# A change to a kernel

A Trainium2 kernel in raw Bass. Each change is traced through the code before it is run; then its result is given, and at the end why.

## The inputs

The reference program's inputs, by name, type and shape:

~~~text
L0_attn_x: float32 [1, 2048, 128]
L0_attn_Wq: float32 [128, 1024]
L0_attn_bq: float32 [1024]
L0_attn_Wk: float32 [128, 1024]
L0_attn_bk: float32 [1024]
L0_attn_Wv: float32 [128, 1024]
L0_attn_bv: float32 [1024]
L0_attn_Wo: float32 [1024, 128]
L0_attn_bo: float32 [128]
L0_ffn_ln1_w: float32 [128]
L0_ffn_ln2_w: float32 [128]
L0_ffn_Wq: float32 [128, 128]
L0_ffn_bq: float32 [128]
L0_ffn_Wk: float32 [128, 32]
L0_ffn_bk: float32 [32]
L0_ffn_Wv: float32 [128, 32]
L0_ffn_bv: float32 [32]
L0_ffn_qn_w: float32 [8]
L0_ffn_kn_w: float32 [8]
L0_ffn_Wg: float32 [8, 8]
L0_ffn_bg: float32 [8]
L0_ffn_Wo: float32 [128, 128]
L0_ffn_bo: float32 [128]
L0_ffn_Wr: float32 [128, 8]
L0_ffn_br: float32 [8]
L0_ffn_W1: float32 [8, 128, 512]
L0_ffn_b1: float32 [8, 512]
L0_ffn_W2: float32 [8, 256, 128]
L0_ffn_b2: float32 [8, 128]
L1_attn_norm_w: float32 [128]
L1_attn_in_proj_w: float32 [772, 128]
L1_attn_conv_w: float32 [256, 4]
L1_attn_conv_b: float32 [256]
L1_attn_A_log: float32 [4]
L1_attn_D: float32 [4]
L1_attn_dt_bias: float32 [4]
L1_attn_out_proj_w: float32 [128, 256]
L1_ffn_w1_w: float32 [512, 128]
L1_ffn_w1_s: float32 [512]
L1_ffn_w2_w: float32 [512, 128]
L1_ffn_w2_s: float32 [512]
L1_ffn_h1_w: float32 [512, 512]
L1_ffn_h1_s: float32 [512]
L1_ffn_h2_w: float32 [512, 512]
L1_ffn_h2_s: float32 [512]
L1_ffn_w3_w: float32 [128, 512]
L1_ffn_w3_s: float32 [128]
~~~

## The kernel

This version passes the check below. Parts that the changes do not touch are left out, as marked.

~~~python
from contextlib import ExitStack
import numpy as np
import concourse.bass as bass
import concourse.mybir as mybir
F32 = mybir.dt.float32
F32R = mybir.dt.float32r
I32, U32 = mybir.dt.int32, mybir.dt.uint32
BF16 = mybir.dt.bfloat16
ALU = mybir.AluOpType
ACT = mybir.ActivationFunctionType
X_AXIS = mybir.AxisListType.X
P = 128
T = 2048
D = 128
NT = T // P
TB = 512
NB = T // TB
TPB = TB // P
HEADS, HD = 16, 64
NC = 32
CHUNK = 64
HC = HEADS * HD // P
NQ, NKV, QD = 16, 4, 8
REP = NQ // NKV
QKV_W = NQ * QD + 2 * NKV * QD
E, HID = 8, 256
# ... lines 27 to 33 left out
BIG = 1e30
# ... lines 35 to 38 left out
SBUFS, PBUFS = 3, 6
class Steps:
    def __init__(self, eng, sem):
        self.eng, self.sem, self.n = eng, sem, 0
    def mark(self, instruction):
        instruction.then_inc(self.sem, 1)
        self.n += 1
        return self.n
    def settle(self):
        self.eng.wait_ge(self.sem, self.n)
    def alone(self, instruction):
        self.mark(instruction)
        self.settle()
# ... lines 52 to 58 left out
def along(ap, n):
    return ap.unsqueeze(1).broadcast_to([ap.shape[0], n] + list(ap.shape[1:]))
def build(nc, io, out):
    ctx = ExitStack()
    with ctx:
        def sb(name, cols, dt=F32, rows=P):
            return ctx.enter_context(nc.sbuf_tensor(name, [rows, cols], dt))
        def sem(name):
            return ctx.enter_context(nc.semaphore(name))
        res = sb("res", NT * D)[:, :].rearrange("p (i d) -> p i d", i=NT)
# ... lines 69 to 72 left out
        with ExitStack() as first_names:
            xn, xnT, row, r1, r2, r3 = (first_names.enter_context(nc.sbuf_tensor(name, [P, cols], F32))
                                    for name, cols in sizes)
        xnr, xnTr, rowr, r1r, r2r, r3r = (sb(name + "r", cols, F32R) for name, cols in sizes)
        xn = xn[:, :].rearrange("p (i d) -> p i d", i=NT)
        xnT = xnT[:, :]
        ident = consts[:, 0:P]
        tri = consts[:, P:2 * P]
# ... lines 81 to 85 left out
        bo_bc = small[:, 128:256]
        bo0_bc = small[:, 256:384]
# ... lines 88 to 112 left out
        cmask = row[:, 904:936]
# ... lines 114 to 139 left out
        wk0 = r3[:, s0:s0 + 1024]
        wv0 = r3[:, s0 + 1024:s0 + 2048]
# ... lines 142 to 149 left out
        summT = r3[:, s1:s1 + NC]
# ... lines 151 to 153 left out
        smx = r3[:, s1 + 64:s1 + 96].rearrange("p (b h) -> p b h", b=2)
        ssm_ = r3[:, s1 + 96:s1 + 128].rearrange("p (b h) -> p b h", b=2)
# ... lines 156 to 174 left out
        tiles, ends, lead, off = (r3[:, m0 + 1024 + 8 * k:m0 + 1032 + 8 * k] for k in range(4))
# ... lines 176 to 187 left out
        first_i, thr, tile_no, modulo = mcon[:, 0:128], mcon[:, 128:144], mcon[:, 144:168], mcon[:, 168:169]
        ones8 = mcon[:, 172:180]
# ... lines 190 to 219 left out
        PAD = KW - 1
# ... lines 221 to 243 left out
        fc = [r3[:, k0 + 512:k0 + 1024], r3[:, k0 + 1024:k0 + 1536], xnT[:, 1024:1536], xnT[:, 1536:2048]]
# ... lines 245 to 261 left out
        ps = ctx.enter_context(nc.psum_tensor("ps", [P, 8, 512], F32))
        vw_rows = nc.dram_tensor("summary_value_rows", (HEADS * NC, D), F32, kind="Internal").ap()
        hbuf = nc.dram_tensor("rows_by_expert", (SLOTS * P, D), F32, kind="Internal").ap()
        b1_rows = nc.dram_tensor("bias_rows", (E, 2 * HID), F32, kind="Internal").ap()
        ybuf = nc.dram_tensor("expert_rows", (SLOTS * P, D), F32, kind="Internal").ap()
# ... lines 267 to 270 left out
        s_wrest = sem("gate_router_weights_loaded")
# ... lines 272 to 284 left out
        s_xnTc = sem("xnT_copied")
# ... lines 286 to 297 left out
        s_summ = sem("chunk_means_ready")
        s_kbd = sem("summary_kv_placed")
        s_vwr = sem("summary_values_in_dram")
        s_vws = sem("summary_values_compact")
        s_msk = sem("diagonals_masked")
        s_og = sem("gated")
        s_wsm = sem("gate_and_router_weights_scaled")
        s_h2 = sem("h2_ready")
        s_sm = sem("summary_softmax_steps")
        s_rden = sem("sums_inverted")
        s_shift = sem("score_bound_ready")
        s_mf = sem("shared_bank_filled")
        s_mr = sem("shared_bank_read")
        s_sub = sem("summary_shifted")
        s_ex = sem("summary_exponentials")
        s_pr = sem("summary_probabilities")
        s_qk = sem("score_pairs")
# ... lines 315 to 398 left out
        def key_tiles(qb):
            diag, full = list(range(TPB * qb + 1, TPB * qb + TPB)), list(range(TPB * qb))
            head = [TPB * qb]
            while diag:
# ... lines 403 to 405 left out
        BLOCKS = [(g, qb, kt, max(0, kt - TPB * qb) * P) for qb in range(NB) for g in range(NKV)
                  for kt in key_tiles(qb)]
        STEPS = len(BLOCKS)
        of_round = lambda g, qb: [k for k, blk in enumerate(BLOCKS) if blk[:2] == (g, qb)]
        LAG = 2
        PAIRED = [(a, qb) for qb in range(NB) for a in range(NKV // 2)]
        FIRST = {(a, qb): of_round(2 * a, qb)[0] for a, qb in PAIRED}
        LAST = {(a, qb): of_round(2 * a + 1, qb)[-1] for a, qb in PAIRED}
        BEGIN = [of_round(0, qb)[0] for qb in range(NB)]
# ... lines 415 to 440 stand in the diff
            return [(what, b) for what in ("D0", "D1", "C", "B")]
        def late(b):
            return [(what, b) for what in ("z0", "z1", "c0", "c1")]
        PROJ = ([("XS", 0)] + early(0) + late(0)[:2] + [("XS", 1)] + late(0)[2:3] + early(1) + [("XS", 2)] + late(0)[3:]
                + early(2) + [("XS", 3)] + late(1)[:2] + early(3) + late(1)[2:] + [("T", 0)] + late(2) + [("T", 1)]
# ... lines 446 to 457 left out
        def summ_chunks(m):
            return (m + 1) * NC // NB
# ... lines 460 to 470 left out
        for unit in FFN_PE:
            FFN_BANKS[unit] = []
            for part in range(2 if unit[0] == "UP" else 1):
                bank = 4 + turn % 4
                FFN_BANKS[unit].append((bank, holder.get(bank)))
                holder[bank] = unit + (part,)
                turn += 1
        def ffn_bank(what, b, o, part=0):
            return FFN_BANKS[what, b, o][part][0]
        def group_tiles(g):
            return range(GROUP * g, min(GROUP * g + GROUP, SLOTS))
        def group_cols(g):
            return slice(GROUP * P * g, P * group_tiles(g).stop)
        res_flat = res.rearrange("p i d -> p (i d)")
# ... lines 485 to 488 left out
        def _(sp):
            for q in range(4):
                sp.dma_start(res[:, 4 * q:4 * q + 4, :],
# ... lines 492 to 500 left out
            sp.dma_start(wk0, io["a_Wk"]).then_inc(s_w0, 16)
            sp.dma_start(wv0, io["a_Wv"]).then_inc(s_w0, 16)
# ... lines 503 to 505 left out
            sp.dma_start(cmask, io["cmask"]).then_inc(s_w0, 16)
            sp.dma_start(bo0_bc, io["a_bo"].broadcast_to([P, D])).then_inc(s_w0, 16)
            sp.wait_ge(s_pad, 1)
            for h in range(NQ):
                sp.dma_start(wg[QD * h:QD * h + QD, QD * h:QD * h + QD], io["f_Wg"]).then_inc(s_wrest, 16)
            for dst, name in ((wo, "f_Wo"), (wr, "f_Wr"), (ln2, "f_ln2"), (bgc, "f_bgc")):
                sp.dma_start(dst, io[name]).then_inc(s_wrest, 16)
            for dst, name, n in ((bo_bc, "f_bo", D), (br_bc, "f_br", E), (rank, "rank", E)):
                sp.dma_start(dst, io[name].broadcast_to([P, n])).then_inc(s_wrest, 16)
            sp.wait_ge(s_blank, 1)
            sp.dma_start(hbuf.rearrange("(t p) d -> p t d", p=P), along(blank, SLOTS)).then_inc(s_blanked, 16)
# ... lines 517 to 526 left out
            sp.wait_ge(s_mr, aux_index["VW", 0] + 1)
# ... lines 528 to 545 left out
            sp.wait_ge(s_mr, aux_index["QUERIES", (NB - 1, NKV - 1)] + 1)
            sp.dma_start(w1, io["f_W1"].rearrange("e p f -> p e f")).then_inc(s_moew, 16)
            sp.wait_ge(s_mr, aux_index["SCORE", NT - 1] + 1)
# ... lines 549 to 551 left out
            for q in range(3):
                sp.dma_start(bias[32 * q:32 * q + E, 0:2 * HID], b1_rows).then_inc(s_biasw, 16)
                sp.dma_start(bias[32 * q:32 * q + E, 2 * HID:], io["f_b2"]).then_inc(s_biasw, 16)
# ... lines 555 to 573 left out
            for b in range(NB):
                sp.wait_ge(s_fin, b + 1)
                sp.dma_start(out[TB * b:TB * b + TB, :].rearrange("(i p) d -> p i d", p=P),
                             res[:, TPB * b:TPB * b + TPB, :]).then_inc(s_out, 16)
            sp.wait_ge(s_out, 16 * NB)
        @block.gpsimd
        def _(pool):
# ... lines 581 to 586 left out
            for g in range(NKV):
                at = slice(32 * g, 32 * g + 32)
# ... lines 589 to 591 left out
            for g in range(NKV):
                at = (QD + 1) * (g % 2) + QD
# ... lines 594 to 599 left out
            pool.wait_ge(s_wrest, 16 * 23)
# ... lines 601 to 604 left out
            for k in DIAG:
                off = BLOCKS[k][3]
                for n in (2 * k, 2 * k + 1):
                    pool.wait_ge(s_exp, n + 1)
                    blk = probs[:, n % PBUFS, :, off:off + P]
                    pool.tensor_tensor(blk, blk, along(tri, 2), ALU.mult).then_inc(s_msk, 1)
            pool.wait_ge(s_biasw, 16 * 6)
            step.alone(pool.memset(biases, 0.0))
            for q in range(3):
                at = slice(32 * q, 32 * q + E)
# ... lines 615 to 637 left out
            for b in range(NB):
                pool.wait_ge(s_xn2, TPB * (b + 1))
                blk = slice(TPB * b, TPB * b + TPB)
                pool.tensor_tensor(res[:, blk, :], res[:, blk, :], xn[:, blk, :], ALU.add).then_inc(s_xnd, 1)
# ... lines 642 to 645 left out
            for i in range(NCH):
# ... lines 647 to 651 left out
                pool.tensor_tensor(mm[:, b], ed[:, b], along(gm[:, b, :], NH), ALU.mult).then_inc(s_cm, 1)
# ... lines 653 to 656 left out
        def _(act):
# ... lines 658 to 662 left out
            for b in range(NB):
                act.wait_ge(s_xnT, b + 1)
                act.activation(xnT[:, b * TB:b * TB + TB], ps[:, b, :], ACT.Copy).then_inc(s_xnTc, 1)
# ... lines 666 to 680 left out
            for k in range(LAST_STEP + 1):
# ... lines 682 to 691 left out
                if k in SUMM_EXP:
                    u = SUMM_EXP[k]
                    act.wait_ge(s_sub, u + 1)
                    blk = sc[:, u % 2, :, 0:summ_chunks(summ_tile(u)[0])]
                    act.activation(blk, blk, ACT.Exp).then_inc(s_ex, 1)
# ... lines 697 to 699 left out
                if k in TANH_AT:
                    act.wait_ge(s_mf, aux_index["GATE", TANH_AT[k]] + 1)
                    act.activation(gate, ps[:, SHARED, :], ACT.Tanh, bias=bgc, scale=0.5).then_inc(s_mr, 1)
            def weights_high(n):
                w, hi, _ = WSPLIT[n]
# ... lines 705 to 870 left out
        def _(pe):
            pe.wait_ge(s_const, 16)
            def normed_transposed(b):
                for i in range(TPB * b, TPB * b + TPB):
                    pe.wait_ge(s_xn, i + 1)
                    m = pe.transpose(ps[:, b, (i % TPB) * P:(i % TPB) * P + P], xn[:, i, :], ident)
                m.then_inc(s_xnT, 1)
            def qkv_products(bank, b, i):
                t = (TPB * b + i) * P
                at = (i % 2) * QKV_W
                return pe.matmul(ps[:, bank, at:at + QKV_W], xnT[:, t:t + P], wqkv, start=True, stop=True)
            for b in range(2):
                normed_transposed(b)
                pe.wait_ge(s_wsc, 1)
                pe.wait_ge(s_xnTc, b + 1)
                for i in range(TPB):
                    qkv_products(4 + 2 * b + i // 2, b, i).then_inc(s_qkvp, 1)
            for b in range(2, NB):
                normed_transposed(b)
            def keys_transposed(bank):
                for i in range(TPB):
# ... lines 892 to 899 stand in the diff
            pe.wait_ge(s_split, 1)
            pe.wait_ge(s_qkvc, 2 * TPB)
            pe.wait_ge(s_xnTc, NB)
            keys_transposed(7).then_inc(s_kt, 1)
            queries_transposed(0, 0).then_inc(s_sqt, 1)
            pe.wait_ge(s_kc, 1)
            pe.wait_ge(s_sel, 1)
            for g in range(NKV):
                at = slice(32 * g, 32 * g + 32)
                pe.matmul(ps[:, 2 * g + 1, :], selk[at, :], keysT[at, :], start=True, stop=True).then_inc(s_skt, 1)
                if g + 1 < NKV:
                    queries_transposed(2 * g + 2, g + 1).then_inc(s_sqt, 1)
            for k in range(LAST_STEP + 1):
                if k < STEPS:
# ... lines 914 to 922 left out
                    elif k == BEGIN[qb]:
                        pe.wait_ge(s_krep, 16 * NQ * qb)
                        pe.wait_ge(s_vp, 2 + qb)
                    if qb and kt == TPB * qb:
                        pe.wait_ge(s_mr, aux_index["QUERIES", (qb, g)] + 1)
                    for n in (2 * k, 2 * k + 1):
                        if n >= SBUFS:
                            pe.wait_ge(s_exp, n - SBUFS + 1)
                        elif n == 1:
                            pe.wait_ge(s_sqc, 2)
                            pe.wait_ge(s_skc, 2)
                        elif n == 2:
# ... lines 935 to 943 left out
                if LAG <= k < STEPS + LAG:
                    v = k - LAG
                    g, qb, kt, off = BLOCKS[v]
                    r = (g // 2, qb)
                    n = PAIRED.index(r)
                    if v == FIRST[r]:
                        if n:
                            pe.wait_ge(s_accc, n)
                        else:
                            pe.wait_ge(s_sqc, NKV)
                    if kt >= TPB * qb:
                        pe.wait_ge(s_msk, 2 * (DIAG.index(v) + 1))
                    else:
                        pe.wait_ge(s_exp, 2 * v + 2)
                    for j in range(REP):
                        m = pe.matmul(ps[32 * j:32 * j + 32, 6, off:TB], vp[:, kt, g, :],
# ... lines 960 to 997 stand in the diff
                        m, i = summ_tile(which)
                        w = summ_chunks(m)
                        t = P * (TPB * m + i)
                        a = pe.matmul(ps[:, SHARED, 0:HEADS * w].rearrange("p (h c) -> p h c", h=HEADS),
                                      xnT[:, t:t + P], gmat[:, :, 0:w], start=True, stop=True)
                    elif what == "TRANSPOSE":
                        pe.wait_ge(s_pr, which + 1)
                        for q in range(summ_tile(which)[0] + 1):
                            a = pe.transpose(ps[:, SHARED, P * q:P * q + P], pr[:, which % 2, P * q:P * q + P], ident)
                    elif what == "OUTPUT":
                        m = summ_tile(which)[0]
                        if m < NB - 1:
                            pe.wait_ge(s_vws, 16 * 10)
                        for q in range(m + 1):
                            a = pe.matmul(ps[:, SHARED, 0:D], ptr[:, P * q:P * q + P], vws[m][:, q, :],
                                          start=(q == 0), stop=(q == m))
# ... lines 1014 to 1020 stand in the diff
                            a = pe.transpose(ps[:, SHARED, P * i:P * i + P], att[:, TPB * which + i, :], ident)
                    elif what == "GATE":
                        pe.wait_ge(s_wrest, 16 * 23)
                        a = pe.matmul(ps[:, SHARED, :], wg, oT, start=True, stop=True)
# ... lines 1025 to 1031 stand in the diff
                        for i in range(TPB):
                            a = pe.transpose(ps[:, SHARED, P * i:P * i + P], xn[:, TPB * which + i, :], ident)
                    else:
# ... lines 1035 to 1041 stand in the diff
            pe.matmul(ps[:, 5, E:2 * E], tri[:, P - 1:P].broadcast_to([P, P]), tot, start=True, stop=True
                      ).then_inc(s_cnts, 1)
            pe.wait_ge(s_diag, 1)
            for m in range(MI):
                pe.matmul(ps[:, 6 + m, :], tri[:, P - 1:P].broadcast_to([P, P]),
                          cdiag[:, m].rearrange("p k j -> p (k j)"), start=True, stop=True).then_inc(s_taprow, 1)
            def slots_transposed(g):
# ... lines 1049 to 1051 left out
                for n, t in enumerate(group_tiles(g)):
# ... lines 1053 to 1059 left out
            for step_ in range(SLOTS + 2):
                if step_ % GROUP == 0 and step_ // GROUP + 1 < NG:
                    slots_transposed(step_ // GROUP + 1)
                if step_ < SLOTS:
                    t = step_
                    e = pe.value_load(expert_i[0:1, t:t + 1], min_val=0, max_val=E - 1)
                    cols_ = bass.ds(e * (2 * HID), 2 * HID)
                    dst = ps[:, 2 + t % 2, :]
                    x = slice(P * t, P * t + P)
# ... lines 1069 to 1084 left out
                if step_ >= 2:
                    t = step_ - 2
                    e = pe.value_load(expert_i[0:1, t:t + 1], min_val=0, max_val=E - 1)
# ... lines 1088 to 1093 left out
                    for c in range(FC):
                        cols_ = bass.ds(e * (FC * D) + c * D, D)
                        x = slice(P * c, P * c + P)
# ... lines 1097 to 1103 left out
            for what, b in PROJ:
                bank = proj_bank(what, b)
                if (what, b) in EARLY:
# ... lines 1107 to 1109 left out
                    elif n >= 4:
                        pe.wait_ge(s_pjv, dve_read(*EARLY[n - 4]))
                elif b >= 1:
# ... lines 1113 to 1129 left out
                elif what == "C":
                    product(pe, ps[:, bank, :], (wCh, wCl), x, start=True, stop=True).then_inc(s_pj, 1)
                elif what == "B":
                    product(pe, ps[:, bank, :], (wBh, wBl), x, start=True, stop=True).then_inc(s_pj, 1)
# ... lines 1134 to 1137 left out
                elif what in ("c0", "c1"):
                    m_ = int(what[1])
                    for k in range(KW):
                        at = slice(b * TB + k, b * TB + k + TB)
# ... lines 1142 to 1160 left out
            def bank_free(unit):
                for bank, before in FFN_BANKS[unit]:
                    if before is None:
                        continue
                    what, b, o, part = before
                    if what == "UP":
                        pe.wait_ge(s_fg if part else s_fm, FO * b + o + 1)
# ... lines 1168 to 1261 left out
        def _(dve):
# ... lines 1263 to 1287 left out
            step.mark(dve.tensor_reduce(mx2[:, 0:1], qn_bc, X_AXIS, ALU.max, apply_absolute_value=True))
            step.mark(dve.tensor_reduce(mx2[:, 1:2], kn_bc, X_AXIS, ALU.max, apply_absolute_value=True))
            step.settle()
# ... lines 1291 to 1295 left out
            step.settle()
            step.mark(dve.memset(qhl_f[:, :, :, 1, 1, 0], 1.0))
            dve.tensor_copy(khl[:, :, :, 1, 1, 0], shift.unsqueeze(2).broadcast_to([P, TPB, NKV])).then_inc(s_shift, 1)
# ... lines 1299 to 1303 left out
            def values_placed(b):
                v = qkv[:, b % 2, :, 160:192].rearrange("p i (g d) -> p i g d", d=QD)
                for odd in range(2):
                    at = (QD + 1) * odd
                    m = dve.tensor_copy(vp[:, TPB * b:TPB * b + TPB, odd::2, at:at + QD], v[:, :, odd::2, :])
                    step.mark(m)
                step.settle()
                dve.sem_inc(s_vp, 1)
            def squares_summed(b):
                dve.tensor_reduce(ssq[:, b], sq.rearrange("p i d h -> p i h d"), X_AXIS, ALU.add).then_inc(s_ssq, 1)
            def rotated(b):
# ... lines 1315 to 1318 left out
                for half, (wa, wb, op) in enumerate(((c_b, s_b, ALU.subtract), (s_b, c_b, ALU.add))):
                    step.mark(dve.tensor_tensor(rot_a, qk[:, :, 0:4, :], wa, ALU.mult))
                    step.mark(dve.tensor_tensor(rot_b, qk[:, :, 4:8, :], wb, ALU.mult))
                    step.settle()
                    step.alone(dve.tensor_tensor(by_pair[:, :, 4 * half:4 * half + 4, :], rot_a, rot_b, op))
            def split(b):
                flat = rot.rearrange("p i h d -> p (i h) d")
                step.alone(dve.reciprocal(ssq[:, b], rr[:, b]))
                step.alone(dve.tensor_tensor(flat, flat, over(ssq[:, b], QD), ALU.mult))
                kr, qr = rot[:, :, NQ:20, :], rot[:, :, 0:NQ, :]
                step.alone(dve.tensor_tensor(kr, kr, kw.unsqueeze(1).unsqueeze(1).broadcast_to([P, TPB, NKV, QD]),
# ... lines 1330 to 1332 left out
                step.settle()
                step.mark(dve.tensor_tensor(khl[:, :, :, 1, 0, :], kr, khl_f[:, :, :, 0, 0, :], ALU.subtract))
                step.mark(dve.tensor_tensor(qhl[:, :, :, 0, 1, :], qr, qhl_f[:, :, :, 0, 0, :], ALU.subtract))
                step.settle()
                step.mark(dve.tensor_copy(khl[:, :, :, 0, 1, :], khl_f[:, :, :, 0, 0, :]))
                step.mark(dve.tensor_copy(qhl[:, :, :, 1, 0, :], qhl_f[:, :, :, 0, 0, :]))
                step.settle()
# ... lines 1340 to 1357 left out
            for g in range(NKV):
                dve.wait_ge(s_sqt, g + 1)
                dve.tensor_copy(qst[:, g, 0:TB], ps[:, 2 * g, :]).then_inc(s_sqc, 1)
                if g >= 2:
                    dve.wait_ge(s_skt, g + 1)
                    dve.tensor_copy(kst[:, g, 0:TB], ps[:, 2 * g + 1, :]).then_inc(s_skv, 1)
            dve.wait_ge(s_ssq, 2)
# ... lines 1365 to 1396 stand in the diff
                    if n >= 2:
                        dve.wait_ge(s_mr, aux_index["ATT", PAIRED[n - 2]] + 1)
                    dve.tensor_copy(accT[:, n % 2, :], ps[:, 6, :]).then_inc(s_accc, 1)
                    continue
                if kind == 2:
                    w = summ_chunks(summ_tile(n)[0])
                    blk = sc[:, n % 2, :, 0:w]
                    dve.wait_ge(s_ex, n + 1)
                    dve.tensor_reduce(ssm_[:, n % 2, :], blk, X_AXIS, ALU.add).then_inc(s_sm, 1)
                    dve.wait_ge(s_sm, 4 * n + 3)
                    dve.reciprocal(ssm_[:, n % 2, :], ssm_[:, n % 2, :]).then_inc(s_sm, 1)
                    dve.wait_ge(s_sm, 4 * n + 4)
                    dve.tensor_tensor(pr[:, n % 2, 0:HEADS * w].rearrange("p (h c) -> p h c", h=HEADS), blk,
                                      over(ssm_[:, n % 2, :], w), ALU.mult).then_inc(s_pr, 1)
                    continue
                if kind == 4:
                    dve.wait_ge(s_qkvc, TPB * (n + 1))
                    qk = qkv[:, n % 2, :, 0:160].rearrange("p i (d h) -> p i d h", d=QD)
                    dve.tensor_tensor(sq, qk, qk, ALU.mult).then_inc(s_sq, 1)
                    dve.wait_ge(s_sq, n + 1)
# ... lines 1417 to 1419 left out
                    continue
                if kind == 5:
                    rotated(n)
                    dve.wait_ge(s_qksd, 3)
                    dve.wait_ge(s_mr, aux_index["QUERIES", (n - 1, NKV - 1)] + 1)
# ... lines 1425 to 1433 stand in the diff
                    dve.scalar_tensor_tensor(oT, gate, 1.0, oT, ALU.add, ALU.mult).then_inc(s_og, 1)
                    continue
                _, what, which = AUX[n]
                if what == "GATE":
                    continue
                dve.wait_ge(s_mf, n + 1)
                bank = ps[:, SHARED, :]
                if what == "SCORE":
                    m, i = summ_tile(which)
                    u, w = which, summ_chunks(m)
                    blk = sc[:, u % 2, :, 0:w]
                    ended = sc[:, u % 2, :, w - NC // NB:w]
                    dve.tensor_tensor(blk, bank[:, 0:HEADS * w].rearrange("p (h c) -> p h c", h=HEADS),
                                      g0[:, :, 0:w], ALU.add).then_inc(s_mr, 1)
                    dve.wait_ge(s_mr, n + 1)
                    dve.tensor_tensor(ended, ended, along(cmask[:, 8 * i:8 * i + 8], HEADS), ALU.add
                                      ).then_inc(s_sm, 1)
                    dve.wait_ge(s_sm, 4 * u + 1)
                    dve.tensor_reduce(smx[:, u % 2, :], blk, X_AXIS, ALU.max).then_inc(s_sm, 1)
                    dve.wait_ge(s_sm, 4 * u + 2)
                    dve.tensor_tensor(blk, blk, over(smx[:, u % 2, :], w), ALU.subtract).then_inc(s_sub, 1)
                elif what == "TRANSPOSE":
                    w = HEADS * summ_chunks(summ_tile(which)[0])
                    dve.tensor_copy(ptr[:, 0:w], bank[:, 0:w]).then_inc(s_mr, 1)
                elif what == "OUTPUT":
                    tile = res[:, which, :]
                    dve.tensor_tensor(tile, tile, bank[:, 0:D], ALU.add).then_inc(s_mr, 1)
                elif what == "QKV":
                    b, half = which
                    for i in range(2):
                        m = qkv_taken(b, 2 * half + i, bank[:, i * QKV_W:(i + 1) * QKV_W])
                        m.then_inc(s_qkvc, 1)
                    dve.wait_ge(s_qkvc, TPB * b + 2 * half + 2)
                    dve.sem_inc(s_mr, 1)
                elif what == "KEYS":
                    if which > 1:
                        dve.wait_ge(s_krep, 16 * NQ * (which - 1))
                    step.alone(dve.tensor_copy(keysT, bank))
                    dve.sem_inc(s_kc, 1)
                    dve.sem_inc(s_mr, 1)
                elif what == "QUERIES":
                    b, g = which
                    dve.tensor_copy(qst[:, g, b * TB:b * TB + TB], bank).then_inc(s_mr, 1)
                elif what == "KV":
                    dve.wait_ge(s_pad, 2)
                    for src, bias_, bd, scale in ((0, bk0, kbd, HD ** -0.5), (256, bv0, vbd, 1.0)):
                        step.alone(dve.tensor_tensor(kvb, bank[:, src:src + 256].rearrange("p (j c) -> p j c", j=HC),
                                                     over(bias_, NC), ALU.add))
# ... lines 1482 to 1484 left out
                        step.settle()
                        dve.sem_inc(s_kbd, 1)
                    dve.sem_inc(s_mr, 1)
                elif what in ("GMAT", "G0", "VW"):
                    dst = {"GMAT": gmat, "G0": g0, "VW": vw}[what]
                    dve.tensor_copy(dst.rearrange("p a b -> p (a b)"), bank).then_inc(s_mr, 1)
                elif what == "ATT":
                    a, qb = which
                    r = PAIRED.index(which)
                    src = bank.rearrange("p (ij m) -> p ij m", m=32)
                    both = rden[:, :, 0:NQ]
                    for odd in range(2):
                        step.mark(dve.reciprocal(rden[:, odd, 0:NQ], src[:, :, (QD + 1) * odd + QD]))
                    step.settle()
                    for odd in range(2):
                        g = 2 * a + odd
                        at = (QD + 1) * odd
                        step.mark(dve.tensor_tensor(
                            att[:, TPB * qb:TPB * qb + TPB, 32 * g:32 * g + 32].rearrange("p i (j d) -> p i j d", d=QD),
                            src[:, :, at:at + QD].rearrange("p (i j) d -> p i j d", i=TPB),
                            over(rden[:, odd, 0:NQ].rearrange("p (i j) -> p i j", i=TPB), QD), ALU.mult))
                    step.settle()
                    dve.sem_inc(s_mr, 1)
                elif what == "WO":
                    blk = xn[:, TPB * which:TPB * which + TPB, :]
                    dve.tensor_tensor(blk, blk, bank.rearrange("p (i d) -> p i d", d=D), ALU.add).then_inc(s_mr, 1)
                    dve.wait_ge(s_mr, n + 1)
                    tiles_ = range(TPB * which, TPB * which + TPB)
                    for i in tiles_:
                        step.mark(dve.bn_stats(stats[:, i, :], xn[:, i, :]))
                    step.settle()
                    for i in tiles_:
                        step.mark(dve.bn_aggr(mv2[:, i, :], stats[:, i, :]))
                    step.settle()
                    at = slice(TPB * which, TPB * which + TPB)
                    step.alone(dve.tensor_tensor(ms2[:, at], mv2[:, at, 0], mv2[:, at, 0], ALU.mult))
                    step.alone(dve.tensor_tensor(ms2[:, at], ms2[:, at], mv2[:, at, 1], ALU.add))
                    if which == NB - 1:
                        dve.sem_inc(s_var, 1)
                elif what in ("OT", "XT"):
                    dve.tensor_copy(oT, bank).then_inc(s_mr, 1)
                else:
                    dve.tensor_copy(lgraw[:, TPB * which:TPB * which + TPB, :].rearrange("p i e -> p (i e)"),
                                    bank[:, 0:TPB * E]).then_inc(s_mr, 1)
            dve.wait_ge(s_sd2, 1)
            step.alone(dve.reciprocal(hs2, sdm))
            dve.wait_ge(s_mr, NAUX)
            step.alone(dve.tensor_tensor(lg, lgraw, over(hs2, E), ALU.mult))
# ... lines 1533 to 1540 left out
            dve.tensor_tensor_scan(upto, first_i, oh, 0.0, ALU.mult, ALU.add).then_inc(s_cnt, 1)
# ... lines 1542 to 1561 left out
            dve.tensor_scalar(pick, expert, modulo, None, ALU.is_equal).then_inc(s_exp_t, 1)
# ... lines 1563 to 1623 left out
            def normalised(q):
                dve.wait_ge(s_yg[q], 16 * TPB)
                blk = slice(TPB * q, TPB * q + TPB)
# ... lines 1627 to 1645 left out
            def xs_low(b):
                dve.wait_ge(s_xsTh, b + 1)
                at = slice(PAD + b * TB, PAD + b * TB + TB)
# ... lines 1649 to 1702 left out
            bank = ps[:, proj_bank("A", 0)]
# ... lines 1704 to 1731 left out
            def chunk_started(i):
# ... lines 1733 to 1740 left out
                dve.tensor_tensor(gm[:, b, :], ps[:, 0, 0:P], tri, ALU.mult).then_inc(s_cx, 1)
# ... lines 1742 to 1762 left out
            def chunk_added(i):
                dve.wait_ge(s_co, i + 1)
                dve.tensor_tensor(res[:, i, :], res[:, i, :], ps[:, 3, 0:D], ALU.add).then_inc(s_ca, 1)
            def down_added(b):
                dve.wait_ge(s_f4, b + 1)
                dve.tensor_tensor(fst, ps[:, ffn_bank("DOWN", b, 0), :].rearrange("p (i d) -> p i d", i=TPB),
                                  along(w3s_bc, TPB), ALU.mult).then_inc(s_fr, 1)
                dve.wait_ge(s_fr, b + 1)
                dve.wait_ge(s_ca, TPB * b + TPB - 1)
                blk = res[:, TPB * b:TPB * b + TPB, :]
# ... lines 1773 to 1808 left out
def kernel(**inputs):
# ... lines 1810 to 1851 left out
    cmask = np.where(CHUNK * c_ <= P * r_ + p_, 0.0, -BIG).astype(np.float32).reshape(P, -1)
# ... lines 1853 to 1864 left out
~~~

## The check

Each version is built for the chip and then run in the instruction-level simulator with its race detector on. The run must end, and the outputs must be finite and agree with the reference within bounds. A version can fail by a data race, a semaphore race, a deadlock, NaN or inf, wrong values, a read of memory that it has not written, or a refusal by the build. The simulator fills memory that was never written with NaN and refuses most reads of bytes that still belong to an earlier tile.

## Change 1, to the kernel above

~~~diff
--- before.py
+++ after.py
@@ -415,26 +415,34 @@
         END = [of_round(NKV - 1, qb)[-1] for qb in range(NB)]
         DIAG = [k for k, (g, qb, kt, _) in enumerate(BLOCKS) if kt >= TPB * qb]
         SHARED = 7
-        SUMM_AT = [26 + 8 * u for u in range(NT)]
-        AUX = sorted(
-            [(at + later, what, u) for u, at in enumerate(SUMM_AT)
-             for later, what in ((0, "SCORE"), (5, "TRANSPOSE"), (7, "OUTPUT"))]
-            + [(LAST[r] + LAG + 2, "ATT", r) for r in PAIRED]
-            + [(END[b] + LAG + at, what, b) for b in range(NB)
-               for at, what in ((4, "OT"), (6, "GATE"), (9, "WO"), (11, "XT"), (13, "LOGITS"))]
-            + [(at + n, "QKV", (b, n)) for b, at in ((2, 17), (3, 19)) for n in range(2)]
-            + [(at, "KEYS", b) for b, at in ((1, 5), (2, 30), (3, 40))]
-            + [(at + 1 + g, "QUERIES", (b, g)) for b, at in ((1, 5), (2, 30), (3, 40)) for g in range(NKV)]
-            + [(11, "KV", 0), (13, "GMAT", 0), (14, "G0", 0), (15, "VW", 0)], key=lambda e: e[0])
+        ASKED = sorted(
+            [(at, 2, "QKV", (b, n)) for b, at in ((2, 2), (3, 6)) for n in range(2)]
+            + [(at, 1, "KEYS", b) for b, at in ((1, 1), (2, 34), (3, 83))]
+            + [(at, 2, "QUERIES", (b, g)) for b, steps in ((1, (2, 10, 20, 28)), (2, (36, 44, 60, 72)),
+                                                           (3, (85, 99, 112, 128))) for g, at in enumerate(steps)]
+            + [(at, 3, what, 0) for at, what in ((14, "KV"), (18, "GMAT"), (22, "G0"), (26, "VW"))]
+            + [(LAST[r] + LAG + 1, 2, "ATT", r) for r in PAIRED]
+            + [(at + later, parts, what, u) for u, at in enumerate(48 + 13 * u // 2 for u in range(NT))
+               for later, parts, what in ((0, 1, "SCORE"), (3.5, 1, "TRANSPOSE"), (4.5, 1, "OUTPUT"))]
+            + [(at + later, parts, what, b) for b, at in enumerate((34, 54, 108, END[NB - 1] + LAG + 4))
+               for later, parts, what in ((0, 1, "OT"), (2, 1, "GATE"), (5, 2, "WO"), (8, 1, "XT"), (10, 1, "LOGITS"))],
+            key=lambda e: e[0])
+        AUX, free = [], 0
+        for at, parts, what, which in ASKED:
+            steps = range(max(free, int(at)), max(free, int(at)) + parts)
+            AUX.append((steps, what, which))
+            free = steps.stop
         NAUX = len(AUX)
         AUX_AT = {}
-        for n, (at, what, which) in enumerate(AUX):
-            AUX_AT.setdefault(at, []).append((n, what, which))
-        aux_index = {(what, which): n for n, (at, what, which) in enumerate(AUX)}
-        LAST_STEP = AUX[-1][0]
-        SUMM_EXP = {at + 2: u for u, at in enumerate(SUMM_AT)}
-        TANH_AT = {END[b] + LAG + 7: b for b in range(NB)}
-        ROOT_AT = 24
+        for n, (steps, what, which) in enumerate(AUX):
+            for part, at in enumerate(steps):
+                AUX_AT.setdefault(at, []).append((n, what, which, part, len(steps)))
+        aux_index = {(what, which): n for n, (_, what, which) in enumerate(AUX)}
+        aux_end = lambda what, which: AUX[aux_index[what, which]][0][-1]
+        LAST_STEP = AUX[-1][0][-1]
+        SUMM_EXP = {aux_end("SCORE", u) + 2: u for u in range(NT)}
+        TANH_AT = {aux_end('GATE', b) + 1: b for b in range(NB)}
+        ROOT_AT = aux_end("QKV", (3, 1)) + 3
         WSPLIT = [(w1f[:, 0:2048], w1h[:, 0:2048], w1l[:, 0:2048]), (w2f, w2h, w2l),
                   (w1f[:, 2048:4096], w1h[:, 2048:4096], w1l[:, 2048:4096])]
         def early(b):
@@ -892,8 +900,8 @@
                     m = pe.transpose(ps[:, bank, P * i:P * i + P], khl_f[:, i].rearrange("p g s r d -> p (g s r d)"),
                                      ident)
                 return m
-            def queries_transposed(bank, g):
-                for i in range(TPB):
+            def queries_transposed(bank, g, tiles=range(TPB)):
+                for i in tiles:
                     src = qhl_f[:, i, REP * g:REP * g + REP].rearrange("p j r s d -> p (j r s d)")
                     m = pe.transpose(ps[:, bank, P * i:P * i + P], src, ident)
                 return m
@@ -960,38 +968,38 @@
                                       probs[:, (2 * v + j // 2) % PBUFS, j % 2, off:TB],
                                       start=(v == FIRST[r]), stop=(v == LAST[r]))
                     m.then_inc(s_pv, 1)
-                for n, what, which in AUX_AT.get(k, ()):
-                    if n:
+                for n, what, which, part, parts in AUX_AT.get(k, ()):
+                    if n and not part:
                         pe.wait_ge(s_mr, n)
-                    else:
+                    elif not part:
                         pe.wait_ge(s_skv, 2)
+                    def share(count):
+                        return range(count * part // parts, count * (part + 1) // parts)
                     if what == "QKV":
                         b, half = which
-                        for i in (2 * half, 2 * half + 1):
-                            a = qkv_products(SHARED, b, i)
+                        for i in share(2):
+                            a = qkv_products(SHARED, b, 2 * half + i)
                     elif what == "KEYS":
                         pe.wait_ge(s_split, which + 1)
                         a = keys_transposed(SHARED)
                     elif what == "QUERIES":
-                        a = queries_transposed(SHARED, which[1])
+                        a = queries_transposed(SHARED, which[1], share(TPB))
                     elif what == "KV":
                         pe.wait_ge(s_w0, 16 * 9)
                         pe.wait_ge(s_summ, 1)
-                        for j in range(HC):
-                            pe.matmul(ps[:, SHARED, NC * j:NC * j + NC], wk0[:, P * j:P * j + P], summT,
-                                      start=True, stop=True)
-                        for j in range(HC):
-                            a = pe.matmul(ps[:, SHARED, 256 + NC * j:256 + NC * j + NC], wv0[:, P * j:P * j + P],
-                                          summT, start=True, stop=True)
+                        for j in share(2 * HC):
+                            w = wk0 if j < HC else wv0
+                            a = pe.matmul(ps[:, SHARED, NC * j:NC * j + NC], w[:, P * (j % HC):P * (j % HC) + P], summT,
+                                          start=True, stop=True)
                     elif what in ("GMAT", "G0"):
                         pe.wait_ge(s_kbd, 1)
-                        for j in range(HC):
+                        for j in share(HC):
                             w = wqT[:, j, :] if what == "GMAT" else bq0[:, j:j + 1].broadcast_to([P, P])
                             a = pe.matmul(ps[:, SHARED, 64 * j:64 * j + 64], w,
                                           kbd[:, j].rearrange("p a c -> p (a c)"), start=True, stop=True)
                     elif what == "VW":
                         pe.wait_ge(s_kbd, 2)
-                        for j in range(HC):
+                        for j in share(HC):
                             a = pe.matmul(ps[64 * (j % 2):64 * (j % 2) + 64, SHARED, P * (j // 2):P * (j // 2) + P],
                                           vbd[:, j].rearrange("p a c -> p (a c)"), wo0[:, j, :], start=True, stop=True)
                     elif what == "SCORE":
@@ -1014,7 +1022,7 @@
                     elif what == "ATT":
                         n = PAIRED.index(which)
                         pe.wait_ge(s_accc, n + 1)
-                        for i in range(TPB):
+                        for i in share(TPB):
                             a = pe.transpose(ps[:, SHARED, P * i:P * i + P], accT[:, n % 2, P * i:P * i + P], ident)
                     elif what == "OT":
                         for i in range(TPB):
@@ -1025,7 +1033,7 @@
                     elif what == "WO":
                         pe.wait_ge(s_og, which + 1)
                         pe.wait_ge(s_wsm, 1)
-                        for i in range(TPB):
+                        for i in share(TPB):
                             a = pe.matmul(ps[:, SHARED, P * i:P * i + P], oT[:, P * i:P * i + P], wo,
                                           start=True, stop=True)
                     elif what == "XT":
@@ -1035,7 +1043,8 @@
                         for i in range(TPB):
                             a = pe.matmul(ps[:, SHARED, E * i:E * i + E], oT[:, P * i:P * i + P], wr,
                                           start=True, stop=True)
-                    a.then_inc(s_mf, 1)
+                    if part == parts - 1:
+                        a.then_inc(s_mf, 1)
             tot = upto.rearrange("p (e i) -> p e i", e=E)[:, :, NT - 1]
             pe.wait_ge(s_cnt, 1)
             pe.matmul(ps[:, 5, 0:E], tri, tot, start=True, stop=True)
@@ -1365,32 +1374,35 @@
             rotated(1)
             dve.wait_ge(s_qksd, 2)
             split(1)
-            dve.wait_ge(s_xnTc, NB)
-            step.mark(dve.tensor_reduce(summT[:, 1:NC],
-                                        xnT[:, 1:1 + CHUNK * (NC - 1)].rearrange("p (c t) -> p c t", t=CHUNK),
-                                        X_AXIS, ALU.add))
-            step.mark(dve.tensor_copy(summT[:, 0:1], xnT[:, 0:1]))
-            step.settle()
-            dve.tensor_scalar(summT[:, 1:NC], summT[:, 1:NC], 1.0 / CHUNK, None, ALU.mult).then_inc(s_summ, 1)
-            step.mark(dve.memset(first_i, 1.0))
-            step.mark(dve.memset(ones8, 1.0))
-            step.mark(dve.memset(modulo, E + 1.0))
-            step.settle()
-            step.mark(dve.tensor_tensor_scan(tile_no, first_i[:, 0:24], first_i[:, 0:24], -1.0, ALU.mult, ALU.add))
-            for q in range(3):
-                at = slice(32 * q, 32 * q + E)
-                step.mark(dve.tensor_reduce(modulo[at], tri[at, at], X_AXIS, ALU.add))
-            step.settle()
-            step.mark(dve.memset(first_i.rearrange("p (e i) -> p e i", e=E)[:, :, 0], 0.0))
-            step.mark(dve.tensor_scalar(thr, tile_no[:, 0:NT], float(P), None, ALU.mult))
-            step.mark(dve.tensor_scalar(modulo, modulo, -1.0, float(E), ALU.mult, ALU.add))
-            step.settle()
-            events = sorted([(at, 3, n) for n, (at, _, _) in enumerate(AUX)]
+            def chunks_averaged():
+                dve.wait_ge(s_xnTc, NB)
+                step.mark(dve.tensor_reduce(summT[:, 1:NC],
+                                            xnT[:, 1:1 + CHUNK * (NC - 1)].rearrange("p (c t) -> p c t", t=CHUNK),
+                                            X_AXIS, ALU.add))
+                step.mark(dve.tensor_copy(summT[:, 0:1], xnT[:, 0:1]))
+                step.settle()
+                dve.tensor_scalar(summT[:, 1:NC], summT[:, 1:NC], 1.0 / CHUNK, None, ALU.mult).then_inc(s_summ, 1)
+            def tables_filled():
+                step.mark(dve.memset(first_i, 1.0))
+                step.mark(dve.memset(ones8, 1.0))
+                step.mark(dve.memset(modulo, E + 1.0))
+                step.settle()
+                step.mark(dve.tensor_tensor_scan(tile_no, first_i[:, 0:24], first_i[:, 0:24], -1.0, ALU.mult, ALU.add))
+                for q in range(3):
+                    at = slice(32 * q, 32 * q + E)
+                    step.mark(dve.tensor_reduce(modulo[at], tri[at, at], X_AXIS, ALU.add))
+                step.settle()
+                step.mark(dve.memset(first_i.rearrange("p (e i) -> p e i", e=E)[:, :, 0], 0.0))
+                step.mark(dve.tensor_scalar(thr, tile_no[:, 0:NT], float(P), None, ALU.mult))
+                step.mark(dve.tensor_scalar(modulo, modulo, -1.0, float(E), ALU.mult, ALU.add))
+                step.settle()
+            events = sorted([(steps[-1], 3, n) for n, (steps, _, _) in enumerate(AUX)]
                             + [(LAST[r] + LAG, 1, n) for n, r in enumerate(PAIRED)]
                             + [(k + 1, 2, u) for k, u in SUMM_EXP.items()]
-                            + [(at, 4, b) for b, at in ((2, 18), (3, 20))]
-                            + [(at, 5, b) for b, at in ((2, 27), (3, 37))]
-                            + [(21, 6, 0)] + [(k, 7, b) for k, b in TANH_AT.items()])
+                            + [(aux_end("QKV", (b, 1)) + 1, 4, b) for b in (2, 3)]
+                            + [(aux_end("QUERIES", (b - 1, NKV - 1)) + 1, 5, b) for b in (2, 3)]
+                            + [(at, 6, n) for n, at in enumerate((32, 35))] + [(k, 7, b) for k, b in TANH_AT.items()]
+                            + [(13, 8, 0), (47, 9, 0)])
             for _, kind, n in events:
                 if kind == 1:
                     dve.wait_ge(s_pv, LAST[PAIRED[n]] + 1)
@@ -1425,9 +1437,17 @@
                     split(n)
                     continue
                 if kind == 6:
-                    step.alone(dve.tensor_tensor(res, res, along(bo0_bc, NT), ALU.add))
-                    dve.wait_ge(s_wrest, 16 * 23)
-                    step.alone(dve.tensor_tensor(xn, xn, along(bo_bc, NT), ALU.add))
+                    if n == 0:
+                        step.alone(dve.tensor_tensor(res, res, along(bo0_bc, NT), ALU.add))
+                    else:
+                        dve.wait_ge(s_wrest, 16 * 23)
+                        step.alone(dve.tensor_tensor(xn, xn, along(bo_bc, NT), ALU.add))
+                    continue
+                if kind == 8:
+                    chunks_averaged()
+                    continue
+                if kind == 9:
+                    tables_filled()
                     continue
                 if kind == 7:
                     dve.wait_ge(s_mr, aux_index["GATE", n] + 1)
~~~

### Trace

1. Hunks in order.
 - Schedule table: `AUX` becomes (steps, what, which) with several parts per item. `SUMM_EXP`, `TANH_AT` and `ROOT_AT` derive from it. All items use PSUM bank 7 (`SHARED`), `s_mf` and `s_mr`.
 - `queries_transposed` gains `tiles`, a subset of the four 128-column pieces.
 - PE item loop: the `s_mr` wait moves to part 0, `share(count)` slices QKV, QUERIES, KV, GMAT, G0 and VW, and the KV loops merge into one over 16.
 - ATT and WO use `share(TPB)`.
 - `s_mf` is incremented on the last part only.
 - DVE: `summT` averaging and the constant tables become functions run as kinds 8 and 9. Kind 6 splits in two. Kinds 4 and 5 get derived steps, and kind 3 uses `steps[-1]`.
 - DVE kind branches: `res` and `xn` bias adds are separated, and the two functions are called.

2. Round geometry. Round (g, qb) has 4(qb+1) key tiles, so qb blocks take 16, 32, 48 and 64 steps. BEGIN is 0, 16, 48, 96 and END is 15, 47, 95, 159. LAST over PAIRED is 7, 15, 31, 47, 71, 95, 127, 159. With `+ LAG + 1`, ATT is asked at 10, 18, 34, 50, 74, 98, 130, 162. Lines 403-405 of `key_tiles` are left out, but the causal tile set `full` plus `diag` plus `head` gives these counts.

3. Allocation, first trips (the sort is stable on `e[0]`, and `free` pushes forward). KEYS1 takes [1]. At 2 come QKV(2,0) [2,3], QKV(2,1) [4,5] and QUERIES(1,0) [6,7]. At 6 come QKV(3,0) [8,9] and QKV(3,1) [10,11]. At 10 come QUERIES(1,1) [12,13] and ATT(0,0) [14,15]. KV takes [16..18], GMAT [19..21], ATT(1,0) [22,23], QUERIES(1,2) [24,25], G0 [26..28], VW [29..31] and QUERIES(1,3) [32,33]. KEYS2, asked at 34, gets [34].

4. Do queries arrive before their rounds? The rounds with qb=1 start at 16, 24, 32 and 40. QUERIES end at 7, 13, 25 and 33, each earlier, and the score side still waits `aux_index["QUERIES", (qb, g)] + 1`. This closes.

5. Does the part split lose coverage or ordering? `share(16)` over 3 parts gives 0-4, 5-9, 10-15. `share(8)` gives 0-1, 2-4, 5-7. `share(2)` over 2 gives 0 and 1. `share(4)` gives 0-1 and 2-3. In KV, column `NC * j` with j=8 is 256, matching the old `256 + NC * j`. The Trainium skill's PSUM page says MATMULs complete in program order, so one `s_mf` increment on the last part covers all parts. Only one item owns bank 7 at a time: part 0 waits `s_mr >= n`. This closes.

6. Does the moved averaging still precede KV? Kind 8 is at 13, after QUERIES(1,1) at (13, 3) is not required: the tuple (13,3,..) sorts first, then (13,8,0). KV begins at PE step 16 and waits `s_summ`. The DVE event for KV is at 18, after kind 8. This closes. Kind 9 at 47 fills tables whose printed first reader, the `upto` scan, stands after the events loop.

7. Can DVE run `split(2)` before it must consume KEYS2? Kind 5 is placed at `aux_end("QUERIES", (b - 1, NKV - 1)) + 1`. For b=2 that is 33+1 = 34. KEYS2's own event is (`steps[-1]`, 3, n) = (34, 3, n). Tuples sort by step and then kind, so (34, 3, KEYS2) comes before (34, 5, 2).
 - On DVE, a kind 3 item first executes `dve.wait_ge(s_mf, n + 1)`, which needs KEYS2's transposes.
 - On PE, KEYS executes `pe.wait_ge(s_split, which + 1)`, that is `s_split >= 3`, before those transposes.
 - `split(0)` serves the opening `pe.wait_ge(s_split, 1)`, and `split(1)` before the loop serves KEYS1's value 2. The third split is in kind 5 for b=2, behind the blocked DVE event. The increment itself is in a left-out line, but the wait values follow the split count.
 DVE waits for PE and PE waits for DVE. The old placement had kind 5 at 27 and KEYS at 30.

8. Is there a second such place with only printed lines? Continue the allocation. ATT(0,1) takes [35,36], OT0 [37], QUERIES(2,0) [38,39], GATE0 [40], WO0 [41,42], XT0 [43], QUERIES(2,1) [44,45] and LOGITS0 [46]. SCORE0 takes [48], ATT(1,1) [50,51], TRANSPOSE0 [52], OUTPUT0 [53], SCORE1 [54], OT1 [55], GATE1 [56], TRANSPOSE1 [57] and OUTPUT1 [58]. WO1 takes [59,60], QUERIES(2,2) [61,62], SCORE2 [63], XT1 [64], LOGITS1 [65], TRANSPOSE2 [66] and OUTPUT2 [67]. SCORE3 is asked at 67 and gets [68]; TRANSPOSE3 is asked at 70.5 and gets [70].

9. Softmax order for these. `SUMM_EXP` is SCORE end + 2 and kind 2 is one later. For u=1 kind 2 is at 57 and TRANSPOSE1 at (57,3), so kind 2 sorts first. For u=2 both are at 66, the same. For u=3 the exponential is at 70 and kind 2 at 71, but TRANSPOSE3's event is (70, 3, n). PE does `pe.wait_ge(s_pr, which + 1)` = 4, while DVE waits in the TRANSPOSE3 event for `s_mf`. The fourth `s_pr` increment is the kind 2 event at 71. This is another circular wait, reached later than step 7's; u=4 repeats it (SCORE4 [76], TRANSPOSE4 [77], kind 2 at 79).

10. Gate order. GATE0 at 40 gives tanh at 41 and kind 7 at 41. WO0 part 0 on PE at 41 waits `s_og`, and the DVE event for WO0 is at 42, after (41,7,0). That closes. For GATE1, kind 7 is at 57 and WO1's event at 60, which also closes. Last trip: OT3 is asked at 165, after ATT at 162, so its inputs precede it.

11. Weighing. The part sharing and bank 7 handoff hold. The event order does not: KEYS2 against kind 5 at step 34 blocks first on every schedule, and TRANSPOSE3 at step 70 would block independently. Neither depends on timing, since both are fixed program order on two in-order queues. The expected first failure is a hang with DVE on `s_mf` and PE on `s_split`.

Verdict before the run: it deadlocks (chance of passing: 3 in 100).

### Result

The version deadlocked.

~~~text
DeadlockException: Deadlock detected!
simulate(): machine quiescent with 49 timeline(s) still parked — deadlock:
  core 0 I-129: parked on SemWait { wait: SyncWait { sync_type: semaphore, id: 126, ant_name: Some("transposed_keys_copied"), wait_mode: sem_ge_imm, wait_value: Some(3), wait_reg: None }, receive_overhead_ns: 0 }
  core 0 I-3024: parked on SemWait { wait: SyncWait { sync_type: semaphore, id: 124, ant_name: Some("block_splits_ready"), wait_mode: sem_ge_imm, wait_value: Some(3), wait_reg: None }, receive_overhead_ns: 29 }
  core 0 I-362: parked on SemWait { wait: SyncWait { sync_type: semaphore, id: 151, ant_name: Some("exponentials"), wait_mode: sem_ge_imm, wait_value: Some(73), wait_reg: None }, receive_overhead_ns: 35 }
~~~

## Trying a fix

Step 7 found it: I-3024's `block_splits_ready` wait for 3 is the tensor engine's KEYS2 wait. I-129 (`transposed_keys_copied`, 3) and I-362 (`exponentials`, 73) are likely downstream; 3 of 49 timelines are shown. Step 9's TRANSPOSE3 and TRANSPOSE4 cycles are mended too.

~~~diff
--- before.py
+++ after.py
@@ -430,5 +430,8 @@
         AUX, free = [], 0
         for at, parts, what, which in ASKED:
-            steps = range(max(free, int(at)), max(free, int(at)) + parts)
+            begin = max(free, int(at))
+            if what == "TRANSPOSE":
+                begin = max(begin, next(s.stop for s, w, u in AUX if (w, u) == ("SCORE", which)) + 2)
+            steps = range(begin, begin + parts)
             AUX.append((steps, what, which))
             free = steps.stop
@@ -1401,5 +1404,5 @@
                             + [(k + 1, 2, u) for k, u in SUMM_EXP.items()]
                             + [(aux_end("QKV", (b, 1)) + 1, 4, b) for b in (2, 3)]
-                            + [(aux_end("QUERIES", (b - 1, NKV - 1)) + 1, 5, b) for b in (2, 3)]
+                            + [(aux_end("QUERIES", (b - 1, NKV - 1)), 5, b) for b in (2, 3)]
                             + [(at, 6, n) for n, at in enumerate((32, 35))] + [(k, 7, b) for k, b in TANH_AT.items()]
                             + [(13, 8, 0), (47, 9, 0)])
~~~

Kind 5 for block 2 becomes (33, 5, 2), after QUERIES(1,3) at (33, 3) and before KEYS2 at 34. Each TRANSPOSE now starts at least three steps after its SCORE, so kind 2 sorts first. Recounted, QUERIES of block 2 still end by 39, 45, 62, 74 and of block 3 by 88, 102, 115, 130, before rounds 48 to 84 and 96 to 144. SCORE items stay five steps apart. Left-out aliases and waits remain the risk. Chance of passing: 77 in 100.

The patched version passed the check.

The run confirms that the patched version passes, though it was not run on a chip. The patch cures both wait cycles by changing the order of events, and leaves every wait in place. Its two hunks ran together, so neither is proven alone. It gives up bank 7 steps, such as 70 before `TRANSPOSE` 3; step 69 was already unused. By a recount, the `SCORE` items of the patched version start five to nine steps apart, not always five. That I-129 and I-362 are downstream stays a guess, the first at left-out lines. The printed lines show no further place to mend.

## Why change 1 failed

The rule comes from the code: two engines that run their instructions in program order hang when each must pass a wait before reaching what the other needs. Before the change, fixed steps kept the third split (27) ahead of `KEYS` 2 (30), and each `TRANSPOSE` two steps behind its kind 2. A chip would hang too; the Trainium skill's page on debugging hangs lists unsatisfiable semaphore waits. Not run on a chip.

The trace in hindsight. The trace's forecast of a hang was right. Step 7 decided it and holds: the message shows the PE half of its cycle. It took the `s_split` increments from left-out lines, and the message bears out that the third is missing. Step 2 rested on left-out lines of `key_tiles`.

The second cycle, of steps 8 and 9, recounts too. The failing run stopped before it, so no run shows it alone. The patched version lacks it: `TRANSPOSE` 3 falls on step 71, where kind 2 sorts first.

To carry over. When item steps are derived by an allocator, list the sorted events of the consuming engine and check that each producer event precedes every event whose filling waits on it, ties on one step included.
